# A change to a kernel

A Trainium2 kernel in raw Bass. Each change is traced through the code before it is run; then its result is given, and at the end why.

## The inputs

The reference program's inputs, by name, type and shape:

~~~text
x: float32 [3750, 256]
src: int32 [123750]
dst: int32 [123750]
edge_type_8: int32 [123750]
L0_gnn_conv_weights: float32 [8, 4, 256, 64]
L0_gnn_attn_l: float32 [8, 4, 64]
L0_gnn_attn_r: float32 [8, 4, 64]
L0_gnn_h_bias: float32 [256]
L0_ffn_gate_w: float32 [256, 8]
L0_ffn_gate_b: float32 [8]
L0_ffn_W1: float32 [8, 256, 512]
L0_ffn_b1: float32 [8, 512]
L0_ffn_W2: float32 [8, 512, 256]
L0_ffn_b2: float32 [8, 256]
~~~

## The kernel

This version passes the check below. Parts that the changes do not touch are left out, as marked.

~~~python
from contextlib import ExitStack
import concourse.bass as bass
from concourse import mybir
ALU = mybir.AluOpType
ACT = mybir.ActivationFunctionType
F32 = mybir.dt.float32
I32 = mybir.dt.int32
U32 = mybir.dt.uint32
AX_X = mybir.AxisListType.X
P = 128
SLOTS = 8
STATIC = 4
CHUNK = 64
# ... lines 14 to 16 left out
MASKED = -1.0e30
EPS = 1e-5
SLOPE = 0.2
class Steps:
    def __init__(self, eng, sem, base=0):
        self.eng, self.sem, self.base, self.n = eng, sem, base, 0
    def did(self, ins):
        ins.then_inc(self.sem, 1)
        self.n += 1
    def wait(self, back=0):
        if self.n - back > 0 or not isinstance(self.base, int):
            self.eng.wait_ge(self.sem, self.base + (self.n - back))
def bc(ap, axis, n):
    ap = ap.unsqueeze(axis)
    shape = list(ap.shape)
    shape[axis] = n
    return ap.to_broadcast(shape)
# ... lines 34 to 59 left out
def build(nc, x, src, dst, etype, conv, attn_l, attn_r, h_bias, gate_w, gate_b, W1, b1, W2, b2, out):
    N, D = x.shape
    E = src.shape[0]
    R, H, _, HD = conv.shape
    NE, _, HID = W1.shape
    KD, KH = D // P, HID // P
    HC = HD + 1
    AGG = H * HC
    ROW = AGG + H
    TN = 125
    T = N // TN
    J = N // TN
    EJ = E // TN
    W = -(-N // P)
    LAST = N - (W - 1) * P
    NF = E // SEARCH
    BW = CHUNK + SLOTS
    NB = E // SLOTS + 2
    NB += -NB % 16
    GN = NB * SLOTS + BW
    NBINS = BIN + 1
# ... lines 81 to 90 left out
    def sem(name):
        return ctx.enter_context(nc.semaphore(name))
    with ctx:
        def sb(name, shape, dt=F32, stack=ctx):
            return stack.enter_context(nc.sbuf_tensor(name, shape, dt))
        ident = sb("ident", [P, P])
        idx_all = sb("idx_all", [P, W, CHUNK], U32)
        typ_all = sb("typ_all", [P, W, CHUNK])
        rank_sb = sb("rank_sb", [P, W, 4], I32)
        nb_row = sb("nb_row", [1, 2 * W], I32)
        slot_id = sb("slot_id", [P, CHUNK])
        phase1(nc, sb, sem, locals())
        phase2(nc, sb, sem, locals())
def phase1(nc, sb, sem, env):
    (x, src, dst, etype, conv, attn_l, attn_r, h_bias, table, node_tab, first_d, edge_row, blocks, start_d,
     ranked, nb_d, ident, idx_all, typ_all, rank_sb, nb_row, slot_id) = (env[k] for k in (
         "x", "src", "dst", "etype", "conv", "attn_l", "attn_r", "h_bias", "table", "node_tab", "first_d",
         "edge_row", "blocks", "start_d", "ranked", "nb_d", "ident", "idx_all", "typ_all", "rank_sb", "nb_row",
         "slot_id"))
    N, D, E, R, H, HD, KD, HC, AGG, ROW, TN, T, J, EJ, W, NF, BW, NB, GN, NBINS = (env[k] for k in (
# ... lines 111 to 121 left out
    with ctx:
# ... lines 123 to 132 left out
        stage = [t(f"stage{i}", [TN, R, ROW]) for i in range(2)]
# ... lines 134 to 159 left out
        hot = scratch[0:TN, 0:NBINS * J].rearrange("p (b j) -> p b j", b=NBINS)
# ... lines 161 to 174 left out
        blk, half, diff = (wide[:, i * W * BW:(i + 1) * W * BW].rearrange("p (w k) -> p w k", w=W) for i in range(3))
# ... lines 176 to 205 left out
        def _(sp):
# ... lines 207 to 223 left out
            sp.dma_start(flat_rows[0:E].rearrange("(p e) -> p e", **flat), erow[:]).then_inc(erow_out, 16)
            sp.dma_start(flat_rows[E:GN].rearrange("(p e) -> p e", p=1), zero_f[:]).then_inc(erow_out, 16)
            sp.wait_ge(erow_out, 32)
            sp.dma_start(blocks, bass.AP(edge_row, 0, [[SLOTS, NB], [1, BW]])).then_inc(blocks_out, 16)
# ... lines 228 to 232 left out
            sp.dma_start(ranked[N:W * P, :], zeros[0:PAD, :]).then_inc(zero_out, 16)
            sp.wait_ge(zero_out, 16)
            sp.wait_ge(ranked_out, 16 * J)
            sp.dma_start(rank_sb[:], ranked.rearrange("(w p) c -> p w c", p=P)).then_inc(rank_in, 16)
# ... lines 237 to 240 left out
            sp.dma_start(nb_row[:], nb_d.rearrange("(o w) c -> o (w c)", o=1)).then_inc(nb_in, 16)
# ... lines 242 to 248 left out
            sp.dma_start(node_tab.rearrange("(t p) d -> p t d", p=TN)[:, :, D:D + RH], er_all[:]).then_inc(node_out, 16)
# ... lines 250 to 253 left out
        def _(pool):
# ... lines 255 to 257 left out
            g.memset(edges_end[:], float(E)).then_inc(pool_const, 1)
# ... lines 259 to 267 left out
            g.iota(slot_i[:], pattern=[[1, CHUNK]], base=0, channel_multiplier=0).then_inc(pool_const, 1)
            pool.wait_ge(chunk_ok, 1)
            for j in range(J):
                g.indirect_dma_start(dchunk[:, j, :], None, dst.rearrange("(c e) -> c e", e=SEARCH),
                                     bass.IndirectOffsetOnAxis(chunk_u[:, j:j + 1], 0)).then_inc(chunk_in[j // 10], 16)
# ... lines 273 to 279 left out
            for w in range(W):
                g.indirect_dma_start(blk[:, w, :], None, blocks,
                                     bass.IndirectOffsetOnAxis(blk_u[:, w:w + 1], 0)).then_inc(blk_in, 16)
            pool.wait_ge(blk_in, 16 * W)
        @block.vector
        def _(dve):
            v = nc.vector
            st = Steps(dve, dstep)
            def go(ins):
                st.did(ins)
                st.wait()
            go(v.memset(ones[:], 1.0))
            for i in range(2):
                for h in range(H):
                    v.memset(stage[i][:, :, h * HC + HD:h * HC + HD + 1], 1.0).then_inc(ones_ok, 1)
# ... lines 295 to 297 left out
            v.scalar_tensor_tensor(out=erow[:], in0=src_sb[:], scalar=float(R), in1=typ_sb[:], op0=ALU.mult,
                                   op1=ALU.add).then_inc(erow_ok, 1)
            def norms(g):
# ... lines 301 to 310 left out
                v.scalar_tensor_tensor(out=nmr[:, s], in0=mv[:, s, 0], scalar=-1.0, in1=rstd[:, s], op0=ALU.mult,
                                       op1=ALU.mult).then_inc(norm_ok, 1)
            norms(0)
            dve.wait_ge(attn_in, 32)
            dve.wait_ge(conv_in, 16 * R * KD)
# ... lines 316 to 340 left out
            v.scalar_tensor_tensor(out=start[:], in0=cnt[:], scalar=float(SEARCH), in1=inner[:], op0=ALU.mult,
                                   op1=ALU.add).then_inc(start_ok, 1)
# ... lines 343 to 351 left out
            v.tensor_tensor(bin_cnt[:], run[:, :, J - 1], bin_st[:], ALU.subtract).then_inc(bins_ok, 1)
# ... lines 353 to 364 left out
            def residual(g):
                dve.wait_ge(xn_ok, (g + 1) * GT)
                s = slice(g * GT, (g + 1) * GT)
                v.tensor_tensor(x_all[:, s, :], x_all[:, s, :], bc(hb[:], 1, GT), ALU.add).then_inc(xb_ok, 1)
# ... lines 369 to 371 left out
            v.tensor_scalar(blk_u[:].bitcast(I32), rank_sb[:, :, 1], 3, None, ALU.logical_shift_right).then_inc(blk_ok, 1)
# ... lines 373 to 380 left out
            dve.wait_ge(blk_in, 16 * W)
# ... lines 382 to 386 left out
            go(v.scalar_tensor_tensor(out=typ_all[:], in0=diff[:, :, 0:CHUNK], scalar=float(R), in1=low,
                                      op0=ALU.mult, op1=ALU.add))
            go(v.tensor_scalar(typ_all[:], typ_all[:], float(R), None, ALU.min))
            residual(2)
        @block.scalar
        def _(act):
            a = nc.scalar
            for r in range(R):
                for k in range(KD):
                    act.dma_start(wc[:, k, r * D:(r + 1) * D].rearrange("p (h d) -> p h d", h=H),
                                  conv[r, :, k * P:(k + 1) * P, :].rearrange("h p d -> p h d")).then_inc(conv_in, 16)
            def normalize(i, par):
                act.wait_ge(norm_ok, i // GT + 1)
                a.activation(xn[par][:], x_all[:, bass.ds(i, 1), :].rearrange("p o d -> p (o d)"), ACT.Identity,
                             bias=nmr[:, bass.ds(i, 1)], scale=rstd[:, bass.ds(i, 1)]).then_inc(xn_ok, 1)
            def transposed(i, par):
                act.wait_ge(tr_ok, i + 1)
                if not isinstance(i, int) or i >= 2:
                    act.wait_ge(score_ok, i - 1)
                a.copy(xnT[par][:], tr_ps[par][:, 0:KD * TN].rearrange("p (k n) -> p k n", k=KD)).then_inc(xnT_ok, 1)
            def evacuate(i, par, pair, ahead):
                if ahead > 1:
                    normalize(i + 2, par)
                if not isinstance(i, int) or i >= 2:
                    act.wait_ge(stored[par], 16 * pair)
                for b in range(FB):
# ... lines 413 to 415 left out
                    a.copy(stage[par][:, b * RB:(b + 1) * RB, 0:AGG].rearrange("p r (h c) -> p r h c", h=H)[:, :, :, 0:HD],
                           feat_ps[b][0:TN, :].rearrange("p (r h d) -> p r h d", r=RB, h=H)).then_inc(feat_free[b], 1)
                act.wait_ge(score_ok, i + 1)
                a.copy(stage[par][:, :, AGG:ROW],
                       score_ps[0:TN, 0:RH].rearrange("p (r h) -> p r h", r=R)).then_inc(stage_ok, 1)
                a.copy(er_all[:, bass.ds(i, 1), :].rearrange("p o c -> p (o c)"),
# ... lines 422 to 425 left out
                act.dma_start(table_v[bass.ds(i, 1)].rearrange("o p c -> (o p) c"),
                              stage[par][:].rearrange("p r c -> p (r c)")).then_inc(stored[par], 16)
# ... lines 428 to 430 left out
            act.wait_ge(ones_ok, 2 * H)
# ... lines 432 to 439 left out
        def _(pe):
            m = nc.tensor
            def transposes(i, par):
                pe.wait_ge(xn_ok, i + 1)
                if not isinstance(i, int) or i >= 2:
# ... lines 445 to 449 left out
            def products(i, par, ahead=True):
                pe.wait_ge(xnT_ok, i + 1)
                for b in range(FB):
                    if b == FB // 2 and ahead:
                        transposes(i + 1, 1 - par)
                    if not isinstance(i, int) or i >= 1:
# ... lines 456 to 460 left out
                if not isinstance(i, int) or i >= 1:
# ... lines 462 to 467 left out
            def tiles(lo, hi):
                with pe.Fori(lo, hi) as pair:
# ... lines 470 to 473 left out
            pe.wait_ge(conv_in, 16 * R * KD)
# ... lines 475 to 484 left out
def phase2(nc, sb, sem, env):
    (W1, b1, W2, b2, gate_w, gate_b, out, table, node_tab, blocks, ident, idx_all, typ_all, rank_sb, nb_row,
     slot_id) = (env[k] for k in (
         "W1", "b1", "W2", "b2", "gate_w", "gate_b", "out", "table", "node_tab", "blocks", "ident", "idx_all",
         "typ_all", "rank_sb", "nb_row", "slot_id"))
    N, D, E, R, H, HD, HC, AGG, ROW, W, LAST, BW, NE, HID, KD, KH = (env[k] for k in (
        "N", "D", "E", "R", "H", "HD", "HC", "AGG", "ROW", "W", "LAST", "BW", "NE", "HID", "KD", "KH"))
    RH = R * H
    R1 = R + 1
    HALF = SLOTS // 2
    NS = STATIC * SLOTS
# ... lines 496 to 502 stand in the diff
    xprod = sb("xprod", [P, HALF, AGG])
    w1 = sb("w1", [P, NE, KD, HID])
    w2 = sb("w2", [P, NE, KH, D])
    b1t = sb("b1t", [P, NE, KH])
# ... lines 507 to 528 stand in the diff
    varp = sb("varp", [P, 1])
    rstd2 = sb("rstd2", [P, 1])
    tmp1 = sb("tmp1", [P, 1])
    z = sb("z", [P, D])
    zT = sb("zT", [P, KD, P])
    hT = [sb(f"hT{i}", [P, KH, P]) for i in range(2)]
    lg = sb("lg", [P, NE])
    mx8 = sb("mx8", [P, NE])
    ix8 = sb("ix8", [P, NE], U32)
    ixf = sb("ixf", [P, 2])
    nm = sb("nm", [P, 1])
    gth = sb("gth", [P, NE])
    gden = sb("gden", [P, NE])
    gp = sb("gp", [P, NE])
    gsum = sb("gsum", [P, 1])
# ... lines 544 to 550 stand in the diff
    xbit_i = sb("xbit_i", [P, 3], I32)
    xbit = sb("xbit", [P, 3, 1])
    xraw = sb("xraw", [P, 1, BW])
    xhalf = sb("xhalf", [P, 1, BW])
    xby = sb("xby", [P, 1, BW])
    xidx_f = sb("xidx_f", [P, 1, CHUNK])
    xidx = sb("xidx", [P, CHUNK], U32)
    xlow = sb("xlow", [P, CHUNK], I32)
    xdeg = sb("xdeg", [P, 1])
    xmask = sb("xmask", [P, CHUNK])
    def bank(name):
        return env["ctx"].enter_context(nc.psum_tensor(name, [P, 512], F32))
    hid_ps = [bank(f"hid_ps{i}") for i in range(2)]
    y_ps = [bank(f"y_ps{i}") for i in range(2)]
    agg_ps, gate_ps, zt_ps = bank("agg_ps"), bank("gate_ps"), bank("zt_ps")
    b2_ps = zt_ps[:, 256:256 + D]
    cwt_ps = gate_ps[0:NE, 128:256]
# ... lines 568 to 573 stand in the diff
    xrows_ready = sem("xrows_ready")
    cleared = sem("cleared")
    node_landed = [sem(f"node_landed{i}") for i in range(2)]
    diff_ok, th_ok, den_ok = sem("diff_ok"), sem("th_ok"), sem("den_ok")
# ... lines 578 to 582 left out
    z_ok, ztr_ok, zT_ok = sem("z_ok"), sem("ztr_ok"), sem("zT_ok")
    logit_ok, gate_in, gth_ok, gden_ok, cw_ok, cwt_ok, cwT_ok, b2_ok = (sem(n) for n in (
        "logit_ok", "gate_in", "gth_ok", "gden_ok", "cw_ok", "cwt_ok", "cwT_ok", "b2_ok"))
# ... lines 586 to 592 stand in the diff
                         "chunk_step", "stage_step"))
    xfront_step, xex_step, xacc_step = sem("xfront_step"), sem("xex_step"), sem("xacc_step")
    def after(eng, s, value):
        if not isinstance(value, int) or value > 0:
            eng.wait_ge(s, value)
    def windows(eng, window):
        for w in range(2):
            window(w, w, 0)
# ... lines 601 to 606 stand in the diff
        def __init__(self, eng, name):
            self.eng = eng
            self.total = eng.alloc_register(f"{name}_total")
            eng.reg_mov(self.total, 0)
        def enter(self, w):
            more = self.eng.value_load(nb_row[0:1, bass.ds(w * 2, 1)], min_val=0, max_val=E // SLOTS + 1 - STATIC)
            return more + STATIC, (0 if isinstance(w, int) and w == 0 else self.eng.snap(self.total, min_val=0))
        def leave(self, w, nb, g):
            self.eng.reg_mov(self.total, (nb - STATIC) + g)
    def further_batches(eng, nb, batch, chunk):
        def chain(s, c, left):
            if s == SLOTS:
                return
            with eng.If(left > s):
                batch(s, c * SLOTS + s if not isinstance(c, int) else s, c)
                chain(s + 1, c, left)
        chain(STATIC, 0, nb)
        with eng.If(nb > SLOTS):
            with eng.Fori(1, (nb + (SLOTS - 1)) >> 3) as c:
                chunk(c)
                chain(0, c, nb - c * SLOTS)
    block = env["ctx"].enter_context(nc.Block())
    @block.sync
    def _(sp):
        w1_v = W1.rearrange("e (k p) n -> p e k n", p=P)
        w2_v = W2.rearrange("e (k p) n -> p e k n", p=P)
        for e in range(NE):
            sp.dma_start(w1[:, e], w1_v[:, e]).then_inc(w_in, 16)
            sp.dma_start(w2[:, e], w2_v[:, e]).then_inc(w_in2, 16)
        bt = Batches(sp, "sp")
        uses = [sp.alloc_register(f"uses{i}") for i in range(2)]
        last_uses = [sp.alloc_register(f"last_uses{i}") for i in range(2)]
        for r in uses + last_uses:
            sp.reg_mov(r, 0)
        def relay(use, landed, halved, ready):
            sp.reg_add(use, use, 16 * HALF)
            with sp.If(halved):
                sp.reg_add(use, use, 16 * HALF)
            sp.wait_ge(landed, sp.snap(use, min_val=16 * HALF))
            sp.sem_inc(ready, 1)
        def window(w, par, half):
            nb, g = bt.enter(w)
            degree = sp.value_load(nb_row[0:1, bass.ds(w * 2 + 1, 1)], min_val=0, max_val=E)
            relay(last_uses[par], row_landed[par][STATIC - 1], degree > NS - HALF, last_ready)
            def batch(s, i, c):
                relay(uses[s % 2], xrow_landed[s % 2], degree > i * SLOTS + HALF, xrows_ready)
            further_batches(sp, nb, batch, lambda c: None)
            bt.leave(w, nb, g)
        windows(sp, window)
# ... lines 656 to 662 stand in the diff
        def gather(buf, landed, idx, col, slots):
            for k in slots:
                q.indirect_dma_start(buf[:, k, :], None, table,
                                     bass.IndirectOffsetOnAxis(idx[:, col + k:col + k + 1], 0)
                                     ).then_inc(landed, 16)
        def scatter(v, par, n=P):
            pool.wait_ge(out_ok, v + 1)
            alone(pool, pool_passed)
            q.indirect_dma_start(out, bass.IndirectOffsetOnAxis(oid[par][0:n, :], 0), xo[par][0:n, :],
                                 None).then_inc(out_done[par], 16)
        def window(w, par, half):
# ... lines 674 to 683 stand in the diff
                    pool.wait_ge(agg_ok, (w - 2) * 2 + (1 + s // 2))
                    alone(pool, pool_passed)
                if isinstance(w, int) and s == STATIC - 1:
                    pool.wait_ge(cleared, 1)
                lo = s * SLOTS
                buf, landed = rows[par][:, lo:lo + SLOTS, :], row_landed[par][s]
                if s < STATIC - 1:
                    gather(buf, landed, idx_st[par], lo, range(SLOTS))
                else:
# ... lines 693 to 704 stand in the diff
            def chunk(c):
                pool.reg_add(chunks, chunks, 1)
                n = pool.snap(chunks, min_val=1)
                pool.wait_ge(xblk_ok, n)
                alone(pool, pool_passed)
                q.indirect_dma_start(xraw[:, 0, :], None, blocks,
# ... lines 711 to 720 stand in the diff
            pool.wait_ge(out_done[i], 16 * (W // 2))
    @block.vector
    def _(dve):
        v = nc.vector
        bt = Batches(dve, "dve")
# ... lines 726 to 751 stand in the diff
            landed()
            st.did(v.tensor_tensor(sc, sc, el, ALU.add))
            st.wait()
            st.did(v.scalar_tensor_tensor(out=out_e.rearrange("p h k -> p k h"), in0=sc, scalar=SLOPE, in1=sc,
                                          op0=ALU.mult, op1=ALU.max))
            st.wait()
        def front(w, par, half):
            st = Steps(dve, front_step, w * N_FRONT)
            def landed():
# ... lines 761 to 772 stand in the diff
            st = Steps(dve, ex_step, w * N_EX)
            dve.wait_ge(den_ok, w + 1)
            st.did(v.reciprocal(rden[:], den[:]))
            st.wait()
            st.did(v.tensor_scalar(ex[:], rden[:], 2.0, -1.0, ALU.mult, ALU.add))
            st.wait()
            return st
        def weigh(w, par, s, st):
            lo = s * SLOTS
            r = rows[par][:, lo:lo + SLOTS, 0:AGG].rearrange("p k (h c) -> p k h c", h=H)
            st.did(v.tensor_tensor(r, r, bc(ex[:, :, lo:lo + SLOTS].rearrange("p h k -> p k h"), 3, HC), ALU.mult))
            if s % 2:
                st.wait()
                a, b = (rows[par][:, i:i + SLOTS, 0:AGG] for i in (lo - SLOTS, lo))
# ... lines 787 to 800 stand in the diff
            v.tensor_tensor(xdiff[:], xebuf[:], bc(m_new[:], 2, S1), ALU.subtract).then_inc(xdiff_ok, 1)
            dve.wait_ge(xdiff_ok, j + 1)
            st.did(v.tensor_copy(xebuf[:, :, SLOTS], m_new[:]))
            assert st.n == N_XFRONT
            st = Steps(dve, xex_step, j * N_XEX + 1)
            dve.wait_ge(xden_ok, j + 1)
            st.did(v.reciprocal(xrden[:], xden[:]))
            st.wait()
            st.did(v.tensor_scalar(xex[:], xrden[:], 2.0, -1.0, ALU.mult, ALU.add))
            st.wait()
            r = xrows[:, buf, :, 0:AGG].rearrange("p k (h c) -> p k h c", h=H)
            st.did(v.tensor_tensor(r, r, bc(xex[:, :, 0:SLOTS].rearrange("p h k -> p k h"), 3, HC), ALU.mult))
            st.wait()
            v.tensor_tensor(xprod[:], xrows[:, buf, 0:HALF, 0:AGG], xrows[:, buf, HALF:SLOTS, 0:AGG], ALU.add
                            ).then_inc(xfolded, 1)
            st.did(v.tensor_tensor(acc[:], acc[:], bc(xex[:, :, SLOTS], 2, HC), ALU.mult))
            st.wait()
            assert st.n == N_XEX
            dve.wait_ge(xagg_ok, j + 1)
            v.tensor_tensor(acc[:], acc[:], agg_ps[:, 0:AGG].rearrange("p (h c) -> p h c", h=H), ALU.add
                            ).then_inc(xacc_step, N_XACC)
            dve.wait_ge(xacc_step, j + 2)
        def post(w, par, half):
# ... lines 824 to 836 stand in the diff
            alone(dve, dve_passed)
            st.did(v.bn_aggr(mv2[:], st6[:]))
            st.wait()
            st.did(v.tensor_scalar(varp[:], mv2[:, 1:2], EPS, None, ALU.add))
            st.wait()
            rsqrt_steps(nc, st, rstd2[:], varp[:], tmp1[:])
            assert st.n == N_POST, st.n
            v.tensor_scalar(z[:], xo[par][:], mv2[:, 0:1], rstd2[:, 0:1], ALU.subtract, ALU.mult).then_inc(z_ok, 1)
        def gate_in_steps(u):
            st = Steps(dve, gate_step, u * N_GATE)
            dve.wait_ge(logit_ok, u + 1)
            st.did(v.tensor_tensor(lg[:], gate_ps[:, 0:NE], gb[:], ALU.add))
            st.wait()
            alone(dve, dve_passed)
            st.did(v.max(mx8[:], lg[:]))
            st.wait()
            v.tensor_scalar(nm[:], mx8[:, 0:1], -0.5, None, ALU.mult).then_inc(gate_in, 1)
            alone(dve, dve_passed)
# ... lines 855 to 858 left out
        def gate_out_steps(u, st):
# ... lines 860 to 862 left out
            st.did(v.tensor_scalar(gp[:], gp[:], 2.0, -1.0, ALU.mult, ALU.add))
            st.wait()
            st.did(v.tensor_reduce(gsum[:], gp[:], AX_X, ALU.add))
            st.wait()
            st.did(v.reciprocal(gsum[:], gsum[:]))
            st.did(v.tensor_scalar(gmask[:], slot_id[:, 0:NE], ixf[:, 0:1], None, ALU.is_equal))
            st.wait()
            st.did(v.scalar_tensor_tensor(out=gmask[:], in0=slot_id[:, 0:NE], scalar=ixf[:, 1:2], in1=gmask[:],
                                          op0=ALU.is_equal, op1=ALU.add))
            st.wait()
            st.did(v.tensor_scalar(gp[:], gp[:], gsum[:, 0:1], None, ALU.mult))
            st.wait()
            assert st.n == N_GATE, st.n
            v.tensor_tensor(cw[:], gp[:], gmask[:], ALU.mult).then_inc(cw_ok, 1)
        def mix_start(u, par):
            st = Steps(dve, mix_step, u * N_MIX)
            dve.wait_ge(cw_ok, u + 1)
            dve.wait_ge(z_ok, u + 1)
            dve.wait_ge(b2_ok, u + 1)
            st.did(v.tensor_tensor(xo[par][:], xo[par][:], b2_ps, ALU.add))
            return st
        def mix(u, par, p, st):
            dve.wait_ge(w2_ok, u * NE + 2 * p + 2)
            for e in (2 * p, 2 * p + 1):
                st.wait()
                st.did(v.scalar_tensor_tensor(out=xo[par][:], in0=y_ps[p % 2][:, (e % 2) * D:(e % 2 + 1) * D],
                                              scalar=cw[:, e:e + 1], in1=xo[par][:], op0=ALU.mult, op1=ALU.add))
            st.wait()
            dve.sem_inc(y_used, 1)
# ... lines 892 to 898 stand in the diff
            def go(ins):
# ... lines 900 to 907 stand in the diff
            for i, by in enumerate((4, 2, 1)):
                go(v.tensor_scalar(xbit_i[:, i:i + 1], xst_i[:], by, None, ALU.bitwise_and))
            go(v.tensor_copy(xbit[:, :, 0], xbit_i[:]))
            for i, by in enumerate((4, 2)):
                go(v.tensor_scalar(xbit[:, i, :], xbit[:, i, :], 1.0 / by, None, ALU.mult))
            dve.wait_ge(xblk_in, n * 16 + 16)
# ... lines 914 to 932 stand in the diff
            if ffn:
                gate_out_steps(u, gate)
            weigh(w, par, 0, st)
            weigh(w, par, 1, st)
            if ffn:
                xo_st = mix_start(u, upar)
                mix(u, upar, 0, xo_st)
            weigh(w, par, 2, st)
# ... lines 941 to 976 stand in the diff
        st = mix_start(u, 1)
        for p in range(PAIRS):
            mix(u, 1, p, st)
        finish(u, 1, st)
    @block.scalar
    def _(act):
# ... lines 983 to 988 left out
        bt = Batches(act, "act")
        def den_of(n, d, d_ok, t, t_ok, out, out_ok):
            act.wait_ge(d_ok, n + 1)
            a.activation(t[:], d[:], ACT.Tanh, scale=0.5).then_inc(t_ok, 1)
            act.wait_ge(t_ok, n + 1)
            a.activation(out[:], t[:], ACT.Copy, bias=1.0, scale=-1.0).then_inc(out_ok, 1)
        def z_in(u):
            act.wait_ge(ztr_ok, u + 1)
            a.copy(zT[:], zt_ps[:, 0:D].rearrange("p (k n) -> p k n", k=KD)).then_inc(zT_ok, 1)
        def gate_den(u):
            act.wait_ge(gate_in, u + 1)
            a.activation(gth[:], lg[:], ACT.Tanh, bias=nm[:, 0:1], scale=0.5).then_inc(gth_ok, 1)
            act.wait_ge(gth_ok, u + 1)
            a.activation(gden[:], gth[:], ACT.Copy, bias=1.0, scale=-1.0).then_inc(gden_ok, 1)
        def gelu(u, e):
            act.wait_ge(hid_ok, u * NE + e + 1)
            after(act, w2_ok, u * NE + e - 1)
# ... lines 1006 to 1011 left out
        def window(w, par, half):
            nb, g = bt.enter(w)
            ffn = not isinstance(w, int) or w > 0
            u = w - 1
# ... lines 1016 to 1036 stand in the diff
        gelu(u, 0)
        gate_den(u)
        for e in range(1, NE):
            gelu(u, e)
# ... lines 1041 to 1043 left out
    def _(pe):
        t = nc.tensor
        bt = Batches(pe, "pe")
        def z_turn(u):
            pe.wait_ge(z_ok, u + 1)
# ... lines 1049 to 1052 left out
            for k in range(KD):
                last = t.matmul(gate_ps[:, 0:NE], zT[:, k, :], gw[:, k, :], start=(k == 0), stop=(k == KD - 1))
            last.then_inc(logit_ok, 1)
        def hidden(u, p):
            for e in (2 * p, 2 * p + 1):
                after(pe, gelu_ok, (u * NE + e - 1) * KH)
# ... lines 1059 to 1063 left out
        def second(u, p):
            after(pe, y_used, u * PAIRS + p - 1)
            for e in (2 * p, 2 * p + 1):
                pe.wait_ge(gelu_ok, (u * NE + e + 1) * KH)
                for k in range(KH):
                    last = t.matmul(y_ps[p % 2][:, (e % 2) * D:(e % 2 + 1) * D], hT[e % 2][:, k, :], w2[:, e, k, :],
# ... lines 1070 to 1077 left out
        def sums(w, par, half):
            pe.wait_ge(folded, w * 2 + (half + 1))
            for k in range(SLOTS):
                last = t.matmul(agg_ps[:, 0:AGG], ident[:], rows[par][:, 2 * half * SLOTS + k, 0:AGG],
                                start=(half == 0 and k == 0), stop=(half == 1 and k == SLOTS - 1))
            last.then_inc(agg_ok, 1)
        def further_sums(j, w):
# ... lines 1085 to 1087 left out
            for k in range(HALF):
                last = t.matmul(agg_ps[:, 0:AGG], ident[:], xprod[:, k, :], start=(k == 0), stop=(k == HALF - 1))
            last.then_inc(xagg_ok, 1)
        def window(w, par, half):
            nb, g = bt.enter(w)
            ffn = not isinstance(w, int) or w > 0
            u = w - 1
            if ffn:
                z_turn(u)
                hidden(u, 0)
                second(u, 0)
                hidden(u, 1)
                cw_turn(u)
# ... lines 1101 to 1110 stand in the diff
            if ffn:
                hidden(u, 3)
                second(u, 3)
            bt.leave(w, nb, g)
        pe.wait_ge(const_in, 64)
        pe.wait_ge(w_in, 16 * NE)
        pe.wait_ge(w_in2, 16 * NE)
        windows(pe, window)
        u = W - 1
        z_turn(u)
        for p in range(PAIRS):
# ... lines 1122 to 1144 left out
~~~

## The check

Each version is built for the chip and then run in the instruction-level simulator with its race detector on. The run must end, and the outputs must be finite and agree with the reference within bounds. A version can fail by a data race, a semaphore race, a deadlock, NaN or inf, wrong values, a read of memory that it has not written, or a refusal by the build. The simulator fills memory that was never written with NaN and refuses most reads of bytes that still belong to an earlier tile. The race detector takes semaphore waits and drains, with what follows from them, as order. Queue order serves between TensorE's matmuls and transposes, except in the row-tile case below; on another engine it does not order a compute instruction's write after an earlier compute instruction's read, whatever the distance. It also counts as data races, when nothing orders them, two engines on one PSUM bank and 32-partition quadrant, reads included; two matmuls from different row tiles of one tiling mode into one bank and quadrant; and two Pool instructions in which different Q7 cores both read or both write the same 16 partitions, the cores being counted from each operand's start partition. A wait on an engine's compute instruction covers its earlier compute instructions. Most reads of SBUF or PSUM bytes last written under another tensor's name are refused, padding included.

## Change 1, to the kernel above

~~~diff
--- before.py
+++ after.py
@@ -496,7 +496,7 @@
     S1 = SLOTS + 1
     PAIRS = NE // 2
     assert PAIRS == STATIC and W % 2 == 0
-    N_FRONT, N_EX, N_BEGIN, N_POST, N_GATE, N_MIX = 7, 6, 4, 21, 11, 1 + NE
+    N_FRONT, N_EX, N_BEGIN, N_POST, N_GATE, N_MIX = 6, 6, 5, 21, 11, 1 + NE
     N_XFRONT, N_XEX, N_XACC, N_CHUNK = 7, 4, 1, 25
     rows = [sb(f"rows{i}", [P, NS, ROW]) for i in range(2)]
     xrows = sb("xrows", [P, 2, SLOTS, ROW])
@@ -507,22 +507,25 @@
     b2s = sb("b2s", [NE, D])
     gw = sb("gw", [P, KD, NE])
     gb = sb("gb", [P, NE])
-    idx_st = [sb(f"idx_st{i}", [P, CHUNK + 1], U32) for i in range(2)]
+    idx_st = [sb(f"idx_st{i}", [P, NS + 1], U32) for i in range(2)]
+    idx_x = [sb(f"idx_x{i}", [P, CHUNK - NS], U32) for i in range(2)]
+    xres = [sb(f"xres{i}", [P, D]) for i in range(2)]
     node_row = [sb(f"node_row{i}", [P, D + RH]) for i in range(2)]
     xo = [sb(f"xo{i}", [P, D]) for i in range(2)]
     oid = [sb(f"oid{i}", [P, 1], U32) for i in range(2)]
-    typ_cur = sb("typ_cur", [P, CHUNK])
-    er9 = sb("er9", [P, H, R1])
+    typ_cur = [sb(f"typ_cur{i}", [P, CHUNK]) for i in range(2)]
+    er9 = [sb(f"er9{i}", [P, H, R1]) for i in range(2)]
     hot9 = sb("hot9", [P, NS, R1])
     er_hot = sb("er_hot", [P, NS, H, R1])
     score = sb("score", [P, NS, H])
     ebuf, diff, th, den, rden, ex = (sb(n, [P, H, NS]) for n in ("ebuf", "e_diff", "th", "den", "rden", "ex"))
     xebuf, xdiff, xth, xden, xrden, xex = (sb(n, [P, H, S1]) for n in ("xebuf", "xdiff", "xth", "xden", "xrden",
                                                                        "xex"))
+    m_win = [sb(f"m_win{i}", [P, H]) for i in range(2)]
     m_new = sb("m_new", [P, H])
     acc = sb("acc", [P, H, HC])
     r4 = sb("r4", [P, H])
-    valid = sb("valid", [P, 1])
+    valid = [sb(f"valid{i}", [P, 1]) for i in range(2)]
     hn = sb("hn", [P, D])
     st6 = sb("st6", [P, 6])
     mv2 = sb("mv2", [P, 2])
@@ -544,7 +547,7 @@
     gmask = sb("gmask", [P, NE])
     cw = sb("cw", [P, NE])
     cwT = sb("cwT", [NE, P])
-    coff = sb("coff", [P, 1])
+    coff = [sb(f"coff{i}", [P, 1]) for i in range(2)]
     xst = sb("xst", [P, 1])
     xst_i = sb("xst_i", [P, 1], I32)
     xblk = sb("xblk", [P, 1], U32)
@@ -568,6 +571,7 @@
     w_in, w_in2, const_in = sem("w_in"), sem("w_in2"), sem("const_in")
     const_ok = sem("const_ok")
     idx_staged = sem("idx_staged")
+    xidx_staged = sem("xidx_staged")
     row_landed = [[sem(f"row_landed{i}_{k}") for k in range(STATIC)] for i in range(2)]
     xrow_landed = [sem(f"xrow_landed{i}") for i in range(2)]
     last_ready = sem("last_ready")
@@ -586,7 +590,7 @@
     hid_ok, gelu_ok, w2_ok, y_used = sem("hid_ok"), sem("gelu_ok"), sem("w2_ok"), sem("y_used")
     out_ok, out_done = sem("out_ok"), [sem(f"out_done{i}") for i in range(2)]
     pool_passed, dve_passed = sem("pool_passed"), sem("dve_passed")
-    clear_step = sem("clear_step")
+    clear_step, take_step = sem("clear_step"), sem("take_step")
     xblk_ok, xblk_in, xidx_ok = sem("xblk_ok"), sem("xblk_in"), sem("xidx_ok")
     (front_step, ex_step, begin_step, post_step, gate_step, mix_step, chunk_step, stage_step) = (
         sem(n) for n in ("front_step", "ex_step", "begin_step", "post_step", "gate_step", "mix_step",
@@ -601,6 +605,8 @@
         with eng.Fori(1, W // 2) as j:
             for par in range(2):
                 window(j * 2 + par, par, j)
+    def within(w):
+        return nc.s_assert_within(w, 2, W - 1, skip_runtime_bounds_check_because="the If around it bounds it")
     def alone(eng, passed):
         eng.sem_inc(passed, 1)
     class Batches:
@@ -656,7 +662,8 @@
     @block.gpsimd
     def _(pool):
         q = nc.gpsimd
-        q.memset(er9[:], MASKED).then_inc(const_ok, 1)
+        for i in range(2):
+            q.memset(er9[i][:], MASKED).then_inc(const_ok, 1)
         bt = Batches(pool, "pool")
         chunks = pool.alloc_register("pool_chunks")
         pool.reg_mov(chunks, 0)
@@ -674,10 +681,10 @@
             nb, g = bt.enter(w)
             degree = pool.value_load(nb_row[0:1, bass.ds(w * 2 + 1, 1)], min_val=0, max_val=E)
             pool.wait_ge(idx_staged, w + 1)
-            after(pool, z_ok, w - 1)
+            after(pool, begin_step, (w - 1) * N_BEGIN)
             alone(pool, pool_passed)
             q.indirect_dma_start(node_row[par][:], None, node_tab,
-                                 bass.IndirectOffsetOnAxis(idx_st[par][:, CHUNK:CHUNK + 1], 0)
+                                 bass.IndirectOffsetOnAxis(idx_st[par][:, NS:NS + 1], 0)
                                  ).then_inc(node_landed[par], 16)
             for s in range(STATIC):
                 if s % 2 == 0 and (not isinstance(w, int) or w >= 2):
@@ -693,12 +700,20 @@
                     gather(buf, landed, idx_st[par], lo, range(HALF))
                     with pool.If(degree > lo + HALF):
                         gather(buf, landed, idx_st[par], lo, range(HALF, SLOTS))
+            if not isinstance(w, int):
+                if par == 0:
+                    with pool.If(half > 1):
+                        scatter(w - 3, 1)
+                else:
+                    scatter(w - 3, 0)
+            pool.wait_ge(xidx_staged, w + 1)
+            alone(pool, pool_passed)
             def batch(s, i, c):
                 k = i - STATIC
                 pool.wait_ge(xfolded, g + (max(k, 1) + 1 if isinstance(k, int) else k + 1))
                 alone(pool, pool_passed)
-                idx = idx_st[par] if isinstance(c, int) else xidx
-                buf, landed, lo = xrows[:, s % 2], xrow_landed[s % 2], s * SLOTS
+                idx, lo = (idx_x[par], (s - STATIC) * SLOTS) if isinstance(c, int) else (xidx, s * SLOTS)
+                buf, landed = xrows[:, s % 2], xrow_landed[s % 2]
                 gather(buf, landed, idx, lo, range(HALF))
                 with pool.If(degree > i * SLOTS + HALF):
                     gather(buf, landed, idx, lo, range(HALF, SLOTS))
@@ -711,10 +726,9 @@
                                      bass.IndirectOffsetOnAxis(xblk[:], 0)).then_inc(xblk_in, 16)
                 pool.wait_ge(xidx_ok, n)
             further_batches(pool, nb, batch, chunk)
-            if not isinstance(w, int) or w >= 2:
-                scatter(w - 2, par)
             bt.leave(w, nb, g)
         windows(pool, window)
+        scatter(W - 3, 1)
         scatter(W - 2, 0)
         scatter(W - 1, 1, LAST)
         for i in range(2):
@@ -726,26 +740,30 @@
         chunks = dve.alloc_register("dve_chunks")
         dve.reg_mov(chunks, 0)
         def stage(w, par):
-            v.tensor_copy(idx_st[par][:, 0:CHUNK], idx_all[:, bass.ds(w, 1), :].rearrange("p o k -> p (o k)")
+            v.tensor_copy(idx_st[par][:, 0:NS], idx_all[:, bass.ds(w, 1), 0:NS].rearrange("p o k -> p (o k)")
                           ).then_inc(stage_step, 1)
             dve.wait_ge(stage_step, w + 1)
-            v.tensor_copy(idx_st[par][:, CHUNK:CHUNK + 1],
+            v.tensor_copy(idx_st[par][:, NS:NS + 1],
                           rank_sb[:, bass.ds(w, 1), 0]).then_inc(idx_staged, 1)
+        def xstage(w, par):
+            v.tensor_copy(idx_x[par][:], idx_all[:, bass.ds(w, 1), NS:CHUNK].rearrange("p o k -> p (o k)")
+                          ).then_inc(xidx_staged, 1)
         def begin(w, par, half):
             st = Steps(dve, begin_step, w * N_BEGIN)
             dve.wait_ge(node_landed[par], (half + 1) * 16)
-            st.did(v.tensor_copy(er9[:, :, 0:R].rearrange("p h r -> p r h"),
+            st.did(v.tensor_copy(er9[par][:, :, 0:R].rearrange("p h r -> p r h"),
                                  node_row[par][:, D:D + RH].rearrange("p (r h) -> p r h", r=R)))
-            st.did(v.memset(coff[:], 0.0))
-            st.did(v.tensor_copy(typ_cur[:], typ_all[:, bass.ds(w, 1), :].rearrange("p o k -> p (o k)")))
-            st.did(v.tensor_scalar(valid[:], rank_sb[:, bass.ds(w, 1), 2], 0.0, None, ALU.is_gt))
+            st.did(v.tensor_copy(xres[par][:], node_row[par][:, 0:D]))
+            st.did(v.memset(coff[par][:], 0.0))
+            st.did(v.tensor_copy(typ_cur[par][:], typ_all[:, bass.ds(w, 1), :].rearrange("p o k -> p (o k)")))
+            st.did(v.tensor_scalar(valid[par][:], rank_sb[:, bass.ds(w, 1), 2], 0.0, None, ALU.is_gt))
             st.wait()
             assert st.n == N_BEGIN
-        def scores(st, n, col, el, landed, out_e):
+        def scores(st, par, n, col, el, landed, out_e):
             hot, eh, sc = hot9[:, 0:n], er_hot[:, 0:n], score[:, 0:n]
-            st.did(v.tensor_tensor(hot, bc(typ_cur[:, col], 2, R1), bc(slot_id[:, 0:R1], 1, n), ALU.is_equal))
-            st.wait()
-            st.did(v.tensor_tensor(eh, bc(er9[:], 1, n), bc(hot, 2, H), ALU.mult))
+            st.did(v.tensor_tensor(hot, bc(typ_cur[par][:, col], 2, R1), bc(slot_id[:, 0:R1], 1, n), ALU.is_equal))
+            st.wait()
+            st.did(v.tensor_tensor(eh, bc(er9[par][:], 1, n), bc(hot, 2, H), ALU.mult))
             st.wait()
             st.did(v.tensor_reduce(sc, eh, AX_X, ALU.add))
             st.wait()
@@ -761,12 +779,10 @@
                 for s in range(STATIC - 1):
                     dve.wait_ge(row_landed[par][s], (half + 1) * (16 * SLOTS))
                 dve.wait_ge(last_ready, w + 1)
-            scores(st, NS, slice(0, NS), rows[par][:, :, AGG:ROW], landed, ebuf[:])
-            st.did(v.tensor_reduce(m_new[:], ebuf[:], AX_X, ALU.max))
-            st.wait()
-            v.tensor_tensor(diff[:], ebuf[:], bc(m_new[:], 2, NS), ALU.subtract).then_inc(diff_ok, 1)
-            st.did(v.tensor_copy(xebuf[:, :, SLOTS], m_new[:]))
-            st.wait()
+            scores(st, par, NS, slice(0, NS), rows[par][:, :, AGG:ROW], landed, ebuf[:])
+            st.did(v.tensor_reduce(m_win[par][:], ebuf[:], AX_X, ALU.max))
+            st.wait()
+            v.tensor_tensor(diff[:], ebuf[:], bc(m_win[par][:], 2, NS), ALU.subtract).then_inc(diff_ok, 1)
             dve.wait_ge(diff_ok, w + 1)
             assert st.n == N_FRONT
         def exps(w):
@@ -787,14 +803,17 @@
                 v.tensor_tensor(a, a, b, ALU.add).then_inc(folded, 1)
             if s == STATIC - 1:
                 assert st.n == N_EX
-        def take(w):
+        def take(w, par, g):
+            dve.wait_ge(xfront_step, g * N_XFRONT + 1)
+            v.tensor_copy(xebuf[:, :, SLOTS], m_win[par][:]).then_inc(take_step, 1)
+            dve.wait_ge(take_step, w + 1)
             dve.wait_ge(agg_ok, w * 2 + 2)
             v.tensor_copy(acc[:], agg_ps[:, 0:AGG].rearrange("p (h c) -> p h c", h=H)).then_inc(acc_ok, 1)
             dve.wait_ge(acc_ok, w + 1)
-        def further(j, buf, col):
+        def further(j, par, buf, col):
             st = Steps(dve, xfront_step, j * N_XFRONT + 1)
             st.wait()
-            scores(st, SLOTS, col, xrows[:, buf, :, AGG:ROW], lambda: dve.wait_ge(xrows_ready, j + 1),
+            scores(st, par, SLOTS, col, xrows[:, buf, :, AGG:ROW], lambda: dve.wait_ge(xrows_ready, j + 1),
                    xebuf[:, :, 0:SLOTS])
             st.did(v.tensor_reduce(m_new[:], xebuf[:], AX_X, ALU.max))
             st.wait()
@@ -824,13 +843,13 @@
             st = Steps(dve, post_step, w * N_POST)
             st.did(v.reciprocal(r4[:], acc[:, :, HD]))
             st.wait()
-            st.did(v.tensor_scalar(r4[:], r4[:], valid[:, 0:1], None, ALU.mult))
+            st.did(v.tensor_scalar(r4[:], r4[:], valid[par][:, 0:1], None, ALU.mult))
             st.wait()
             st.did(v.tensor_tensor(hn[:].rearrange("p (h d) -> p h d", h=H), acc[:, :, 0:HD], bc(r4[:], 2, HD),
                                    ALU.mult))
             st.wait()
             after(dve, out_done[par], half * 16)
-            st.did(v.tensor_tensor(xo[par][:], hn[:], node_row[par][:, 0:D], ALU.add))
+            st.did(v.tensor_tensor(xo[par][:], hn[:], xres[par][:], ALU.add))
             st.wait()
             st.did(v.bn_stats(st6[:], xo[par][:]))
             st.wait()
@@ -892,7 +911,7 @@
         def finish(u, par, st):
             assert st.n == N_MIX
             v.tensor_copy(oid[par][:], rank_sb[:, bass.ds(u, 1), 0]).then_inc(out_ok, 1)
-        def further_chunk(w):
+        def further_chunk(w, par):
             n = dve.snap(chunks, min_val=0)
             dve.reg_add(chunks, chunks, 1)
             st = Steps(dve, chunk_step, n * N_CHUNK)
@@ -900,8 +919,8 @@
                 st.did(ins)
                 st.wait()
             one = bass.ds(w, 1)
-            go(v.tensor_scalar(coff[:], coff[:], float(CHUNK), None, ALU.add))
-            go(v.tensor_tensor(xst[:], coff[:], rank_sb[:, one, 1], ALU.add))
+            go(v.tensor_scalar(coff[par][:], coff[par][:], float(CHUNK), None, ALU.add))
+            go(v.tensor_tensor(xst[:], coff[par][:], rank_sb[:, one, 1], ALU.add))
             go(v.tensor_scalar(xst_i[:], xst[:], float(E), None, ALU.min))
             go(v.tensor_scalar(xblk[:].bitcast(I32), xst_i[:], 3, None, ALU.logical_shift_right))
             dve.sem_inc(xblk_ok, 1)
@@ -914,19 +933,17 @@
             shift_steps(nc, st, xidx_f[:], xraw[:], xby[:], xhalf[:], [xbit[:, i, :] for i in range(3)], CHUNK)
             go(v.tensor_copy(xidx[:], xidx_f[:, 0, :]))
             go(v.tensor_scalar(xlow[:], xidx[:].bitcast(I32), R - 1, None, ALU.bitwise_and))
-            go(v.tensor_tensor(xdeg[:], rank_sb[:, one, 2], coff[:], ALU.subtract))
+            go(v.tensor_tensor(xdeg[:], rank_sb[:, one, 2], coff[par][:], ALU.subtract))
             go(v.tensor_scalar(xmask[:], slot_id[:], xdeg[:, 0:1], None, ALU.is_ge))
-            go(v.scalar_tensor_tensor(out=typ_cur[:], in0=xmask[:], scalar=float(R), in1=xlow[:], op0=ALU.mult,
+            go(v.scalar_tensor_tensor(out=typ_cur[par][:], in0=xmask[:], scalar=float(R), in1=xlow[:], op0=ALU.mult,
                                       op1=ALU.add))
-            go(v.tensor_scalar(typ_cur[:], typ_cur[:], float(R), None, ALU.min))
+            go(v.tensor_scalar(typ_cur[par][:], typ_cur[par][:], float(R), None, ALU.min))
             assert st.n == N_CHUNK, st.n
             dve.sem_inc(xidx_ok, 1)
         def window(w, par, half):
             nb, g = bt.enter(w)
             u, upar = w - 1, 1 - par
             ffn = not isinstance(w, int) or w > 0
-            begin(w, par, half)
-            front(w, par, half)
             if ffn:
                 gate = gate_in_steps(u)
             st = exps(w)
@@ -941,36 +958,55 @@
             weigh(w, par, 3, st)
             if ffn:
                 mix(u, upar, 1, xo_st)
-                mix(u, upar, 2, xo_st)
-            take(w)
+            def prepare(n):
+                begin(n, 1 - par, half + par)
+                front(n, 1 - par, half + par)
+            if isinstance(w, int) or par == 0:
+                prepare(w + 1)
+                if isinstance(w, int):
+                    stage(w + 3, 1 - par)
+                else:
+                    with dve.If(w < W - 3):
+                        stage(within(w + 3), 1 - par)
+            else:
+                with dve.If(w < W - 1):
+                    prepare(within(w + 1))
+                with dve.If(w < W - 3):
+                    stage(within(w + 3), 1 - par)
+            take(w, par, g)
             with dve.If(nb > STATIC):
                 with dve.Fori(STATIC, nb) as i:
                     with dve.If(6 < (SLOTS - 1) - (i & (SLOTS - 1))):
-                        further_chunk(w)
-                    further(i - STATIC + g, i & 1, bass.ds((i & (SLOTS - 1)) * SLOTS, SLOTS))
+                        further_chunk(w, par)
+                    further(i - STATIC + g, par, i & 1, bass.ds((i & (SLOTS - 1)) * SLOTS, SLOTS))
             post(w, par, half)
             if ffn:
-                mix(u, upar, PAIRS - 1, xo_st)
+                mix(u, upar, 2, xo_st)
+                mix(u, upar, 3, xo_st)
                 finish(u, upar, xo_st)
-            if not isinstance(w, int):
+            if isinstance(w, int):
+                xstage(w + 2, par)
+            else:
                 with dve.If(w < W - 2):
-                    stage(nc.s_assert_within(w + 2, 2, W - 1, skip_runtime_bounds_check_because="the If bounds it"),
-                          par)
-            else:
-                stage(w + 2, par)
+                    xstage(within(w + 2), par)
             bt.leave(w, nb, g)
         for s in (xfront_step, xex_step, xacc_step):
             dve.sem_inc(s, 1)
         dve.sem_inc(xfolded, 2)
         stage(0, 0)
         stage(1, 1)
+        xstage(0, 0)
+        xstage(1, 1)
         v.memset(rows[0][:, NS - HALF:NS, :], 0.0).then_inc(clear_step, 1)
         v.memset(rows[1][:, NS - HALF:NS, :], 0.0).then_inc(clear_step, 1)
         v.memset(xrows[:, :, HALF:SLOTS, :], 0.0).then_inc(clear_step, 1)
         dve.wait_ge(clear_step, 3)
         dve.sem_inc(cleared, 1)
-        dve.wait_ge(const_ok, 1)
+        dve.wait_ge(const_ok, 2)
         dve.wait_ge(const_in, 64)
+        begin(0, 0, 0)
+        front(0, 0, 0)
+        stage(2, 0)
         windows(dve, window)
         u = W - 1
         gate_out_steps(u, gate_in_steps(u))
@@ -1016,21 +1052,25 @@
             if ffn:
                 z_in(u)
                 gelu(u, 0)
-            den_of(w, diff, diff_ok, th, th_ok, den, den_ok)
-            if ffn:
                 gate_den(u)
                 for e in range(1, 4):
                     gelu(u, e)
                 cwt_in(u)
-                for e in range(4, NE - 2):
+                for e in range(4, 6):
                     gelu(u, e)
+            if isinstance(w, int) or par == 0:
+                den_of(w + 1, diff, diff_ok, th, th_ok, den, den_ok)
+            else:
+                with act.If(w < W - 1):
+                    den_of(w + 1, diff, diff_ok, th, th_ok, den, den_ok)
             with act.If(nb > STATIC):
                 with act.Fori(STATIC, nb) as i:
                     den_of(i - STATIC + g, xdiff, xdiff_ok, xth, xth_ok, xden, xden_ok)
             if ffn:
-                for e in range(NE - 2, NE):
+                for e in range(6, NE):
                     gelu(u, e)
             bt.leave(w, nb, g)
+        den_of(0, diff, diff_ok, th, th_ok, den, den_ok)
         windows(act, window)
         u = W - 1
         z_in(u)
@@ -1101,10 +1141,10 @@
                 second(u, 1)
                 b2_term(u)
             sums(w, par, 0)
+            sums(w, par, 1)
             if ffn:
                 hidden(u, 2)
                 second(u, 2)
-            sums(w, par, 1)
             with pe.If(nb > STATIC):
                 with pe.Fori(STATIC, nb) as i:
                     further_sums(i - STATIC + g, w)
~~~

### Trace

1. Hunks in order.
- Constants: N_FRONT 7 to 6, N_BEGIN 4 to 5.
- Buffers: idx_st shrinks to NS+1 columns. New: idx_x, xres, m_win. Doubled: typ_cur, er9, valid, coff.
- Semaphores: xidx_staged and take_step are new. `within` is a new helper.
- Pool: two er9 memsets, node_row gated by begin_step, scatter(w-3) before the batches, a wait on xidx_staged, and batches that read idx_x.
- DVE: stage is split, begin copies xres, front uses m_win, take fills xebuf's last slot. prepare(w+1) and stage(w+3) now stand before take(w). mix 2 and 3 follow post. A prologue runs begin/front(0) and stage(2,0).
- ACT: den_of(w+1) follows gelu 5, with den_of(0) in front of the windows.
- PE: both sums come before hidden(u,2).

2. Counts. scores makes 5 steps and the max reduce makes 6, which is N_FRONT. begin makes er9, xres, coff, typ_cur, valid: 5. exps makes 2 and weigh makes 4: 6. The er9 memsets raise const_ok twice and DVE waits for 2. These all agree.

3. Indices of prepare. At w=0 it is begin(1,1,0), waiting node_landed[1] >= 16. At w=1 it is begin(2,0,1), waiting node_landed[0] >= 32. At w=2j+1 half is j+1. The last window is guarded by `w < W - 1`. Correct.

4. Can stage(w+3, 1-par) overwrite idx_st under a gather? It follows front(w+1), which waits for row_landed of the first three groups and `last_ready` >= w+2; begin has waited for the node gather. All readers of that buffer have landed. stage(2,0) follows front(0) likewise. Stage order is 0,1,2,3,4,..., so `stage_step >= w+1` matches.

5. idx_x: xstage(w+2,par) runs after the further loop of w, where each batch waited xrows_ready. Pool waits `xidx_staged, w + 1`. Its width is 64-32=32 columns, and lo=(s-4)*8 reaches columns 0..31. No overlap.

6. node_row[par] at window w: Pool waits begin_step >= (w-1)*5, which means begin(w-2) has finished. post now reads xres instead. xres[par] is rewritten by begin(w+2), issued in window w+1, after post(w) has waited on its add.

7. xebuf slot 8 and m_win: take waits xfront_step >= 7g+1, so the previous copy into xebuf is complete, and xdiff_ok was waited on. take_step then orders the new copy before further. m_win[par] is next written by front(w+2), after that wait. diff: front(w+1) rewrites it after exps(w) waited den_ok >= w+1, so ACT's read is done.

8. Scatter: w=2 has half=1 and is skipped; w=3 does scatter(0,0); w=4 does scatter(1,1); w=W-1 does W-4; the tail does W-3, W-2, W-1. post(w) waits for out_done of w-2, which Pool issues in window w+1 after static gathers needing agg_ok of w-1. At w=W-1 the tail's scatter(W-3,1) serves it. No cycle here.

9. PE and ACT: sums(w,par,1) needs folded 2w+2 from weigh 3, which needs nothing of hidden 2. mix 1 needs second(u,1), already issued. gelu 4 and 5 wait for hidden(u,2), behind sums. second(u,3) needs y_used >= 4u+2, given by mix 1. mix 2 and 3 read y_ps[0] and y_ps[1] after w2_ok. agg_ps is overwritten by sums(w+1) only after a fold that DVE issues after its reads for w. No circular wait.

10. Does prepare(w+1) depend on something that waits for further(w)? Pool's window w issues the static gathers of w, then `further_batches(pool, nb, batch, chunk)`, and only then enters window w+1, whose node_row gather raises node_landed[1-par]. DVE's window w waits in begin(w+1) for that gather before it reaches `take` and `further`.

11. Trip by trip, with g=0 in window 0. xfolded starts at 2 by `dve.sem_inc(xfolded, 2)`.
- nb=4: no batches; Pool goes to window 1 and prepare(1) completes.
- nb=5: k=0 waits xfolded >= 2, which passes.
- nb=6: k=1 waits >= 0+1+1=2, which passes. Both xrows buffers are filled. SP relays both without needing DVE and reaches the relay for window 1.
- nb=7: k=2 waits >= 0+2+1=3. The third increment comes from further(0), `.then_inc(xfolded, 1)`, which DVE issues only after prepare(1). prepare(1) waits node_landed[1] >= 16, whose gather lies after k=2 on Pool. Pool waits for DVE and DVE waits for Pool.

12. The same holds at a general w: once DVE has finished further of w-1, xfolded stands at g+2 and k=2 wants g+3. Window W-1 escapes, since it has no prepare. For nb > 8, chunk's `pool.wait_ge(xblk_ok, n)` also needs further_chunk, behind prepare too. In the old order begin and front of w+1 came after further(w), so Pool was never held.

13. Is there another route to that gather? Each engine runs its stream in order, and node_landed is raised only by the gather in Pool's own window w+1. SP's relay cannot raise it either. No escape exists.

14. Does the input reach nb >= 7, a degree above 48? The line computing nb_d is left out, as is the input. The static part gathers at least 28 slots in every window (`degree > lo + HALF` guards only the last four), though nodes are ranked. This suggests mean degrees near 30, where a maximum near 50 is ordinary. The kernel also carries a full path for degrees past 64. Reaching 49 is likely but not proved.

15. New operands: copies and memsets lie in SBUF, and `node_row[par][:, 0:D]` is written by the gather awaited in begin. SBUF growth is a few KiB at most and the total cannot be formed from the print. The register form of DVE's guarded calls is bounded by `within` under its If.

16. Weighing. No data race, semaphore race or unwritten read turned up. The one fault is the wait cycle of step 11, certain on every schedule once a window before the last has seven batches, and absent if all have six or fewer. The forecast is a deadlock: Pool held on xfolded, DVE on node_landed. If degrees stay at 48 or less, the version would pass, with idx_st's early refill as the riskiest access, closed by `dve.wait_ge(last_ready, w + 1)`.

Verdict before the run: it deadlocks (chance of passing: 36 in 100).

### Result

The version deadlocked.

~~~text
DeadlockException: Deadlock detected!
simulate(): machine quiescent with 15 timeline(s) still parked — deadlock:
  Core 0: DVE waits for PL, PL waits for DVE.
  The program has branches, so an instruction said to be still to come may never run.
  Core 0: DVE is stuck at I-5118 (TensorCopy, kernel.py:754): node_landed1 (Sem175) is 0 and must be >= 16. PL I-3043 (DMACopy, ke
~~~

## Trying a fix

Step 11 found this cycle: DVE's `node_landed1`, 0 of 16, is window 0's `begin(1, 1, 0)`; Pool's line is cut. Preparing after `further` frees Pool and SP's `last_ready` together; ACT's `den_of(w + 1, ...)` must follow, else it withholds `xden_ok` while awaiting `diff_ok`.

~~~diff
--- before.py
+++ after.py
@@ -959,4 +959,10 @@
             if ffn:
                 mix(u, upar, 1, xo_st)
+            take(w, par, g)
+            with dve.If(nb > STATIC):
+                with dve.Fori(STATIC, nb) as i:
+                    with dve.If(6 < (SLOTS - 1) - (i & (SLOTS - 1))):
+                        further_chunk(w, par)
+                    further(i - STATIC + g, par, i & 1, bass.ds((i & (SLOTS - 1)) * SLOTS, SLOTS))
             def prepare(n):
                 begin(n, 1 - par, half + par)
@@ -974,10 +980,4 @@
                 with dve.If(w < W - 3):
                     stage(within(w + 3), 1 - par)
-            take(w, par, g)
-            with dve.If(nb > STATIC):
-                with dve.Fori(STATIC, nb) as i:
-                    with dve.If(6 < (SLOTS - 1) - (i & (SLOTS - 1))):
-                        further_chunk(w, par)
-                    further(i - STATIC + g, par, i & 1, bass.ds((i & (SLOTS - 1)) * SLOTS, SLOTS))
             post(w, par, half)
             if ffn:
@@ -1059,4 +1059,7 @@
                 for e in range(4, 6):
                     gelu(u, e)
+            with act.If(nb > STATIC):
+                with act.Fori(STATIC, nb) as i:
+                    den_of(i - STATIC + g, xdiff, xdiff_ok, xth, xth_ok, xden, xden_ok)
             if isinstance(w, int) or par == 0:
                 den_of(w + 1, diff, diff_ok, th, th_ok, den, den_ok)
@@ -1064,7 +1067,4 @@
                 with act.If(w < W - 1):
                     den_of(w + 1, diff, diff_ok, th, th_ok, den, den_ok)
-            with act.If(nb > STATIC):
-                with act.Fori(STATIC, nb) as i:
-                    den_of(i - STATIC + g, xdiff, xdiff_ok, xth, xth_ok, xden, xden_ok)
             if ffn:
                 for e in range(6, NE):
~~~

Every batch of window w is now consumed before DVE waits for window w+1, so Pool and SP can advance; ACT serves `xdiff_ok` first as well. Preparation still precedes `post` and mixes 2 and 3. No counts or buffers change, and the paired buffers keep `post(w)` safe. The risk is a hidden second fault in later windows, which the first run never reached, such as the `xidx_staged` increments or the deferred scatters. Chance of passing: 77 in 100.

The patched version passed the check.

The pass agrees with that cause: DVE now consumes window w's batches before it prepares w+1. It was not run on a chip. The patch cures the cycle, and no run tested the DVE and ACT moves singly. It gives up running `begin(w + 1)`, `front(w + 1)` and `den_of(w + 1, ...)` ahead of the further batches. Moving Pool's static gathers and SP's `last_ready` relay ahead of their batches instead would be another place to mend.

## Why change 1 failed

The rule comes from the code: each engine runs its stream in order, so a wait must not stand before the instructions that let its setter advance. Before the change, `begin` and `front` of the next window followed this window's `further` loop, which protected them.

A chip would hang too. The cycle is in the program's own waits, and the Trainium skill's "Debugging Trainium Hangs" lists unsatisfiable semaphore waits as a cause of hangs.

The trace in hindsight. The forecast of a deadlock was right, for the right cause; Pool's wait on `xfolded` is read from the code, since its line in the message is cut. Step 10 found the order and step 11 decided it; both hold, and the patched version's pass agrees with them.

Step 13 considered SP only as a setter of `node_landed`. It left out a further dependence: SP's relay for window 1 also stands behind window 0's batch relays, so moving Pool's gathers alone would leave `front(w + 1)` waiting on `last_ready`.

Step 14 rested on left-out lines and a guess about degrees. The result bears out that window 0 had enough batches to block Pool, so likely at least seven. Step 16's pass for degrees of 48 or less is not run.

To carry over. When one engine's work for the next window is moved ahead of a loop, check that every engine feeding that work can reach its own next-window part without waiting for a trip of the loop; otherwise keep the work behind the loop. Count how many trips the seeded semaphores let the feeder run ahead.
